# A change to a kernel

A Trainium2 kernel in raw Bass. Each change is traced through the code before it is run; then its result is given, and at the end why.

## The inputs

The reference program's inputs, by name, type and shape:

~~~text
L0_attn_inp: float32 [4, 2048, 512]
L0_attn_W_in: float32 [512, 2048]
L0_attn_conv_w: float32 [4, 1, 1024]
L0_attn_conv_b: float32 [1024]
L0_attn_W_x: float32 [1024, 32]
L0_attn_W_dt: float32 [1024, 1024]
L0_attn_b_dt: float32 [1024]
L0_attn_W_out: float32 [1024, 512]
L0_attn_A: float32 [1024, 16]
L0_attn_D: float32 [1024]
L0_ffn_W_r: float32 [512, 512]
L0_ffn_W_k: float32 [512, 512]
L0_ffn_W_v: float32 [512, 512]
L0_ffn_mu_r: float32 [512]
L0_ffn_mu_k: float32 [512]
~~~

## The kernel

This version passes the check below. Parts that the changes do not touch are left out, as marked.

~~~python
from contextlib import ExitStack
import concourse.bass as bass
from concourse import mybir
F32 = mybir.dt.float32
F32R = mybir.dt.float32r
ALU = mybir.AluOpType
ACT = mybir.ActivationFunctionType
P = 128
BATCH, SEQ, DM = 4, 2048, 512
DI, DS, KC = 1024, 16, 4
EPS = 1e-5
NB = DM // P
ND = DI // P
PAD_L, PAD_R = 1, 2
FT = 512
FJ = FT // P
FC = SEQ // FT
NX = FC
T = 256
TJ = T // P
TH = T + PAD_L + PAD_R
MC = SEQ // T
SG = 4
SD = 2
NG = DS // SG
NU = NG * ND
NC = 4
NH = 8
NM = 4
NL = 4
# ... lines 31 to 38 stand in the diff
    with ExitStack() as ctx:
        def sb(n, shape, dt=F32):
            return ctx.enter_context(nc.sbuf_tensor(f"{name}_{n}", shape, dt))
        def sem(n):
            return ctx.enter_context(nc.semaphore(f"{name}_{n}"))
# ... lines 44 to 59 stand in the diff
        ve = sb("ve", [P, 2, FJ])
        rstd = sb("rstd", [P, 2, FJ])
        shift2 = sb("shift2", [P, FJ])
        gain2 = sb("gain2", [P, FJ])
        mark = sb("mark", [P, 1])
        xhT = sb("xhT", [P, 2, NB, FT + 1])
        xr_hi = sb("xr_hi", [P, NB, FT], F32R)
        xr_lo = sb("xr_lo", [P, NB, FT], F32R)
        xk_hi = sb("xk_hi", [P, NB, FT], F32R)
        xk_lo = sb("xk_lo", [P, NB, FT], F32R)
        ka = sb("ka", [P, NB, FT])
        ka_hi = sb("ka_hi", [P, NB, FT], F32R)
# ... lines 72 to 87 stand in the diff
        s_st = sem("ln_chain")
        s_ve = sem("variance_ready")
        s_rs = sem("rstd_ready")
        s_hx = sem("hx_ready")
# ... lines 92 to 116 left out
        s_out = ahead.s_out if mixer else sem("out_stored")
        s_ht = ahead.s_ht if mixer else None
# ... lines 119 to 126 left out
        def over_chunks(eng, prologue, body):
            if prologue:
                prologue()
            with eng.Fori(0, BATCH - 1) as b:
                for c in range(FC):
                    body(b, c, FC * b + c, 0)
            for c in range(FC):
                body(BATCH - 1, c, FC * (BATCH - 1) + c, FC - c)
        def norms_before_2(i, left):
# ... lines 136 to 146 stand in the diff
                if c == NX - 1:
                    sp.wait_ge(s_wt, 3 * NB)
                sp.dma_start(x[c][:, :, :], x_v[c]).then_inc(s_x[c], 16)
            if mixer:
                for dst, src in ahead.vectors:
                    sp.dma_start(dst, src, allow_slow_non_contiguous=True).then_inc(ahead.s_wv, 16)
                sp.wait_ge(s_pad, 1)
                for b in range(BATCH):
# ... lines 155 to 162 stand in the diff
                    sp.wait_ge(s_out, 16 * i)
                    for half in range(2):
                        columns = slice(half * DI, (half + 1) * DI)
                        sp.dma_start(ahead.w_in[:, :, columns], ahead.w_in_dram[:, columns].rearrange(
                            "(f p) n -> p f n", p=P)).then_inc(s_wi, 16)
                    sp.wait_ge(s_ht, pads + 16 * i)
                    sp.dma_start(ahead.hT0[:, :, :], hT_pad[:, :, 0:TH]).then_inc(ahead.s_h0, 16)
                sp.wait_ge(s_xs if mixer else s_x1, i + 1)
# ... lines 171 to 176 stand in the diff
                    sp.dma_start(hT_pad[:, :, bass.ds(ROW * b + PAD_L + c * FT, FT)], h2T[:, :, 0:FT]).then_inc(s_ht, 16)
            over_chunks(sp, None, body)
            if not mixer:
                sp.wait_ge(s_out, 16 * BATCH * FC)
        @block.gpsimd
        def _(pool):
# ... lines 183 to 187 left out
            if mixer:
                nc.gpsimd.memset(zpad[:, :, :], 0.0).then_inc(s_pad, 1)
                nc.gpsimd.memset(mean_w[:, :], 1.0 / DM).then_inc(s_mw, 1)
# ... lines 191 to 211 left out
            def body(b, c, i, left):
                if left == 0 or left > 2:
                    shift(i + 2, c % 2)
                if mixer:
                    power(1, norms_before_2(i, left))
                if left == 0 or left > 3:
                    power(0, norms_before_2(i, left) + 1 if mixer else i + 3)
            over_chunks(pool, prologue, body)
        @block.scalar
        def _(act):
# ... lines 222 to 229 left out
            def copy_xhT(i, slot, seq_start):
# ... lines 231 to 234 left out
                else:
                    act.wait_ge(s_tc, NB * i)
                    nc.scalar.activation(xhT[:, slot, :, 0], xhT[:, 1 - slot, :, FT], ACT.Copy).then_inc(s_prev, 1)
                for f in range(NB):
                    act.wait_ge(s_t, NB * i + f + 1)
                    nc.scalar.activation(xhT[:, slot, f, 1:FT + 1], ps_t[f % 2][:, :], ACT.Copy).then_inc(s_tc, 1)
# ... lines 241 to 250 left out
            def copy_k(i, tiles=range(NB)):
                for d in tiles:
                    act.wait_ge(s_kr, 2 * NB * i + d + 1)
                    nc.scalar.activation(ka[:, d, :], ps_kr[d % 2][:, :], ACT.Relu).then_inc(s_kre, 1)
                    act.wait_ge(s_kre, 2 * NB * i + d + 1)
                    nc.scalar.activation(ka[:, d, :], ka[:, d, :], ACT.Square).then_inc(s_sq, 1)
                    act.wait_ge(s_sq, NB * i + d + 1)
                    nc.scalar.activation(ka_hi[:, d, :], ka[:, d, :], ACT.Copy).then_inc(s_relu, 1)
            def copy_r(i, tiles):
                if not (isinstance(i, int) and i == 0):
                    act.wait_ge(s_x1, i)
                for j in tiles:
                    act.wait_ge(s_kr, 2 * NB * i + NB + j + 1)
                    nc.scalar.activation(rt[:, j, :], ps_kr[j % 2][:, :], ACT.Tanh, scale=0.5).then_inc(s_kre, 1)
# ... lines 265 to 269 left out
            def add_second_norm(i, c):
                for j in range(FJ):
                    ins = nc.scalar.activation(x[c][:, j, :], x[c][:, j, :], ACT.Identity, bias=shift2[:, j:j + 1],
                                               scale=gain2[:, j:j + 1])
                ins.then_inc(s_xs, 1)
            def copy_h2T(i, blocks):
                for f in blocks:
                    act.wait_ge(s_t2, NB * i + f + 1)
                    nc.scalar.activation(h2T[:, f, 0:FT], ps_t[f % 2][:, :], ACT.Copy).then_inc(s_t2c, 1)
# ... lines 279 to 293 left out
            def body(b, c, i, left):
                if left == 0 or left > 2:
                    copy_xhT(i + 2, c % 2, c + 2 == FC)
                if left == 0 or left > 1:
                    copy_k(i + 1)
                if mixer:
                    second_norm(i, c)
                if left == 0 or left > 1:
                    copy_r(i + 1, range(2))
# ... lines 303 to 309 stand in the diff
                if left == 0 or left > 1:
                    copy_r(i + 1, range(2, FJ))
                if mixer:
                    copy_h2T(i, range(2, NB))
                    if left == 1:
                        add_second_norm(i, c)
                if left == 0 or left > 2:
                    high_xr(i + 2)
            over_chunks(act, prologue, body)
        @block.vector
        def _(dve):
            V = nc.vector
            def statistics(which, src, k):
                st = 2 * FJ * k
                for j in range(FJ):
                    V.bn_stats(out=stats[:, j, :], in_=src[:, j, :]).then_inc(s_st, 1)
                dve.wait_ge(s_st, st + FJ)
                V.memset(mark[:, :], 0.0)
                for j in range(FJ):
                    V.bn_aggr(out=mv[:, which, j, :], in_=stats[:, j, :]).then_inc(s_st, 1)
                dve.wait_ge(s_st, st + 2 * FJ)
                V.tensor_scalar(ve[:, which], mv[:, which, :, 1], EPS, None, ALU.add).then_inc(s_ve, 1)
# ... lines 332 to 338 left out
            def norm1(i, slot, k, nth):
                dve.wait_ge(s_x[slot], 16 * nth)
# ... lines 341 to 344 left out
            def mixed(i, slot, n, lo, hi, done, low):
# ... lines 346 to 353 left out
                for f in range(NB):
                    V.scalar_tensor_tensor(out=mix[:, f, :], in0=dsh[:, f, :], scalar=mu[:, n, f:f + 1],
                                           in1=xhT[:, slot, f, 0:FT], op0=ALU.mult, op1=ALU.add).then_inc(done, 1)
                dve.wait_ge(s_hi, 2 * i + 1 - n)
                V.tensor_tensor(lo[:, :, :], mix[:, :, :], hi[:, :, :].bitcast(F32), ALU.subtract).then_inc(low, 1)
# ... lines 359 to 367 left out
            def centre(half):
                for c in range(2 * half, 2 * half + 2):
                    dve.wait_ge(s_mean, c + 1)
                    for f in range(NB):
                        w = ahead.w_in[:, f, 512 * c:512 * (c + 1)]
                        ins = V.tensor_tensor(w, w, ps_kr[c % 2][:, :], ALU.subtract)
# ... lines 374 to 379 left out
            def first_mixed_k():
# ... lines 381 to 385 left out
                for f in range(NB):
                    dve.wait_ge(s_hi0, f + 1)
                    ins = V.tensor_tensor(xk_lo[:, f, :], mix[:, f, :], xk_hi[:, f, :].bitcast(F32), ALU.subtract)
# ... lines 389 to 401 left out
            def body(b, c, i, left):
                if mixer and left == 1:
                    centre(0)
                for j in range(FJ):
                    dve.wait_ge(s_v, FJ * i + j + 1)
                    dve.wait_ge(s_kre, 2 * NB * i + NB + j + 1)
                    V.scalar_tensor_tensor(out=rt[:, j, :], in0=rt[:, j, :], scalar=1.0, in1=ps_v[j][:, :],
                                           op0=ALU.add, op1=ALU.mult).then_inc(s_vt, 1)
                dve.wait_ge(s_vt, FJ * (i + 1))
                for j in range(FJ):
                    ins = V.scalar_tensor_tensor(out=x[c][:, j, :], in0=rt[:, j, :], scalar=0.25,
                                                 in1=x[c][:, j, :], op0=ALU.mult, op1=ALU.add)
                ins.then_inc(s_x1, 1)
                if mixer:
                    dve.wait_ge(s_x1, i + 1)
                    statistics(1, x[c], norms_before_2(i, left))
                    if not (isinstance(i, int) and i == 0):
                        dve.wait_ge(s_xs, i)
                    V.scalar_tensor_tensor(out=shift2[:, :], in0=mv[:, 1, :, 0], scalar=-1.0, in1=rstd[:, 1],
                                           op0=ALU.mult, op1=ALU.mult)
                    V.tensor_scalar(gain2[:, :], rstd[:, 1], 1.0, None, ALU.add).then_inc(s_nb, 1)
                if mixer and left == 1:
                    centre(1)
                if left == 0 or left > 1:
                    split_k(i + 1)
                if left == 0 or left > 2:
                    mixed_k(i + 2, c % 2)
                if left == 0 or left > 3:
                    nth = (b if c + 3 < FC else b + 1) + 1
                    norm1(i + 3, (c + 3) % NX, norms_before_2(i, left) + 1 if mixer else i + 3, nth)
                if left == 0 or left > 2:
                    mixed_r(i + 2, c % 2)
            over_chunks(dve, None, body)
        @block.tensor
        def _(pe):
            M = nc.tensor
            def turn_weights(nth, of=range(NB)):
                for g, n, c in groups(nth, of):
# ... lines 440 to 445 left out
                    for o in range(NB):
                        ins = M.transpose(ps_t[c % 2][:, o * P:(o + 1) * P],
                                          w_nat[n][:, o, c * P:(c + 1) * P], ident[:, :])
                    ins.then_inc(s_wt, 1)
            def turn(i, src, ready, done, copied_before, blocks=range(NB)):
                pe.wait_ge(ready, FJ * (i + 1))
                for f in blocks:
                    copied_before(f)
                    for j in range(FJ):
                        ins = M.transpose(ps_t[f % 2][:, j * P:(j + 1) * P], src[:, j, f * P:(f + 1) * P], ident[:, :])
# ... lines 456 to 481 left out
            def split_product(ps, terms):
                last = len(terms) - 1
                for n, (a_hi, a_lo, b_hi, b_lo) in enumerate(terms):
                    M.matmul(ps, a_hi, b_lo, start=(n == 0), stop=False)
                    M.matmul(ps, a_hi, b_hi, start=False, stop=False)
                    ins = M.matmul(ps, a_lo, b_hi, start=False, stop=(n == last))
                return ins
            def k_products(i, tiles=range(NB)):
                pe.wait_ge(s_xk, i + 1)
                for d in tiles:
                    bank_free(2 * NB * i + d, isinstance(i, int) and i == 0 and d < 2)
                    o = slice(d * P, (d + 1) * P)
                    ins = split_product(ps_kr[d % 2][:, :], [
                        (w_hi[:, 1, f, o], w_lo[:, 1, f, o], xk_hi[:, f, :], xk_lo[:, f, :]) for f in range(NB)])
                    ins.then_inc(s_kr, 1)
            def r_products(i, tiles=range(FJ)):
                pe.wait_ge(s_xr, i + 1)
                for j in tiles:
                    bank_free(2 * NB * i + NB + j, False)
                    t = slice(j * P, (j + 1) * P)
                    ins = split_product(ps_kr[j % 2][:, :], [
                        (xr_hi[:, f, t], xr_lo[:, f, t], w_hi[:, 0, f, :], w_lo[:, 0, f, :]) for f in range(NB)])
                    ins.then_inc(s_kr, 1)
            def v_products(i, c):
# ... lines 506 to 508 left out
                else:
                    pe.wait_ge(s_vt, FJ * i)
                for j in range(FJ):
                    t = slice(j * P, (j + 1) * P)
                    ins = split_product(ps_v[j][:, :], [
                        (ka_hi[:, d, t], ka_lo[:, d, t], w_hi[:, 2, d, :], w_lo[:, 2, d, :]) for d in range(NB)])
                    ins.then_inc(s_v, 1)
# ... lines 516 to 526 left out
            def w_in_means(half):
                for c in range(2 * half, 2 * half + 2):
                    if half:
                        pe.wait_ge(s_cen, c - 1)
                    for f in range(NB):
                        ins = M.matmul(ps_kr[c % 2][:, :], mean_w[:, :], ahead.w_in[:, f, 512 * c:512 * (c + 1)],
                                       start=(f == 0), stop=(f == NB - 1))
                    ins.then_inc(s_mean, 1)
            def body(b, c, i, left):
                if mixer and left == 1:
                    pe.wait_ge(s_wi, 16 * 2)
                    pe.wait_ge(s_mw, 1)
                    pe.wait_ge(s_kre, 2 * NB * BATCH * FC)
                    w_in_means(0)
                v_products(i, c)
                if mixer and left == 1:
                    w_in_means(1)
                if left == 0 or left > 2:
                    turn1(i + 2)
                if left == 0 or left > 1:
                    k_products(i + 1)
                    r_products(i + 1, range(2))
                if mixer:
                    turn2(i, range(2))
                if left == 0 or left > 1:
                    r_products(i + 1, range(2, FJ))
                if mixer:
                    turn2(i, range(2, NB))
# ... lines 555 to 561 stand in the diff
    with ExitStack() as ctx:
        def sb(n, shape):
            return ctx.enter_context(nc.sbuf_tensor(f"mx_{n}", shape, F32))
        def sem(n):
            return ctx.enter_context(nc.semaphore(f"mx_{n}"))
        ident = sb("ident", [P, P])
        w_in_sb, w_x_sb = ahead.w_in, ahead.w_x
        w_dt_sb = sb("w_dt", [P, ND, DI])
        w_out_sb = sb("w_out", [P, ND, DM])
        cw, cb, bdt, d_sb, a_sb = ahead.cw, ahead.cb, ahead.bdt, ahead.d, ahead.a
# ... lines 572 to 577 left out
        gy = sb("gy", [P, 2, ND, T])
        bs = sb("bs", [P, NG, SG, T])
# ... lines 580 to 584 left out
        xo = sb("xo", [P, TJ, DM])
        ps_y = [ctx.enter_context(nc.psum_tensor(f"mx_ps_y{n}", [P, 512], F32)) for n in range(2)]
        ps_da = [ctx.enter_context(nc.psum_tensor(f"mx_ps_da{n}", [P, SD, T], F32)) for n in range(NA)]
        ps_m = [ctx.enter_context(nc.psum_tensor(f"mx_ps_m{n}", [P, 512], F32)) for n in range(NP)]
# ... lines 589 to 592 left out
        s_ht = [ahead.s_h0, sem("hT_loaded1")]
        s_pi = sem("input_in_psum")
        s_pz = sem("gate_in_psum")
        s_pb = sem("bc_in_psum")
        s_pd = sem("dt_in_psum")
        s_po = sem("out_steps_summed")
        s_c0 = sem("conv_tap0")
        s_cv = sem("conv_steps")
        s_cq = sem("conv_ready")
# ... lines 602 to 607 left out
        s_rl = sem("dt_relu")
# ... lines 609 to 620 left out
        s_r = sem("sbuf_states_summed")
        s_zc = sem("z_copied")
        s_zs = sem("z_silu")
        s_yd = sem("yd_ready")
# ... lines 625 to 631 stand in the diff
        GATE_AT = [NG * b - 11 for b in range(ND)]
        BC_AT = [-10]
        DT_AT = [NG * b - 8 for b in range(ND)]
        U_SILU_AT = [2 * NG * k - NU - 3 for k in range(ND // 2)]
        Z_SILU_AT = [2 * NG * k - 3 for k in range(ND // 2)]
# ... lines 637 to 642 stand in the diff
        KEEP_LAG, PAIR_LAG, SUMC_LAG, SUM_LAG = 1, 3, 3, 4
        EARLIEST = IN_AT[0]
        DA_BANK = [p % NA for p in range(2 * NU - 1)] + [1]
# ... lines 646 to 652 stand in the diff
        def due_after(units, n, lag=0):
            return [b for b, at in enumerate(units) if at + lag == NU + n]
        def m_bank(b):
            return ps_m[b % 2]
        def in_bank(b):
            return ps_m[(b + 1) % 2]
        ps_c = ps_m[2]
        def over_chunks(eng, prologue, body, sequence=None, epilogue=None):
            if prologue:
                prologue()
            if sequence:
# ... lines 664 to 674 stand in the diff
        def _(sp):
            def load_hT(b, c, par):
                sp.dma_start(hT[par][:, :, :], hT_pad[:, :, bass.ds(ROW * b + T * c, TH)]).then_inc(s_ht[par], 16)
            def spread(g, dst, done, first):
                rows = bc_dram[first + SG * g:first + SG * (g + 1), :].rearrange("s t -> (s t)")
                sp.dma_start(dst[:, g].rearrange("p s t -> p (s t)"),
                             rows.unsqueeze(0).to_broadcast([P, SG * T])).then_inc(done[g], 16)
            def store_bc(i):
                sp.wait_ge(s_bc, 16 * (i + 1))
                sp.dma_start(bc_dram[:, :], bc[:, :]).then_inc(s_bcd, 16)
            def store_out(i):
                sp.wait_ge(s_o, TJ * (i + 1))
# ... lines 687 to 693 stand in the diff
                    sp.wait_ge(s_m1, NU * i + NU - NG + g + 1)
                    spread(g, bs, s_bl, 0)
                if not is0(i):
                    store_out(i - 1)
                for g in range(NG):
                    if g == 1 and not is0(i):
                        sp.wait_ge(s_out, 16 * i)
                    sp.wait_ge(s_m2, NU * i + NU - NG + g + 1)
                    sp.wait_ge(s_pr, NU * i + NU - NG + g + 1)
                    spread(g, cs, s_cl, DS)
                    if g == 1 and not is0(i):
                        sp.dma_start(xo[:, :, :], xs_v[i]).then_inc(s_x, 16)
            load_hT(0, 1, 1)
# ... lines 707 to 713 stand in the diff
            for g in range(NG):
                spread(g, bs, s_bl, 0)
                spread(g, cs, s_cl, DS)
            def last_pair(b):
                for par in range(2):
                    chunk(MC * b + MC - 2 + par, par, b + 1, par)
            for par in range(2):
                chunk(par, par, 0, 2 + par)
            with sp.Fori(1, MC // 2 - 1) as c2:
# ... lines 723 to 735 stand in the diff
            G.memset(ident[:, :], 0.0).then_inc(s_id, 1)
            pool.wait_ge(s_id, 1)
            G.affine_select(out=ident[:, :], in_=ident[:, :], compare_op=ALU.not_equal, fill=1.0,
                            base=0, pattern=[[-1, P]], channel_multiplier=1).then_inc(s_id, 1)
            def add_log(c, b):
                d = dl[:, b % NL, :]
                pool.wait_ge(s_sp, ND * c + (b + 1))
                G.tensor_tensor(d, d, en[:, b % 2, :], ALU.add).then_inc(s_dl, 1)
# ... lines 744 to 754 left out
            def body(i, par):
                for n in range(NU):
                    b, g = divmod(n, NG)
                    if g == 0:
                        pool.wait_ge(s_dl, ND * i + b + 1)
                        G.tensor_tensor(du[:, b % 2, :], dl[:, b % NL, :], u[:, par, b, :], ALU.mult).then_inc(s_du, 1)
                    if b == 0:
                        pool.wait_ge(s_bl[g], 16 * (i + 1))
                    if g == 0:
                        pool.wait_ge(s_du, ND * i + b + 1)
                    if not (is0(i) and n < NM):
                        pool.wait_ge(s_sc, 2 * NU * i + 2 * (n - NM + 1))
                    G.tensor_tensor(dbu[:, n % NM], bs[:, g], bcast(du[:, b % 2, :], SG), ALU.mult).then_inc(s_m1, 1)
                    if n >= PAIR_LAG:
                        times_c(i, n - PAIR_LAG)
                    elif not is0(i):
                        times_c(i - 1, NU + n - PAIR_LAG)
                    for bb, s in due(DT_AT, n, i, ADD):
                        add_log(i + s, bb)
# ... lines 774 to 779 left out
        def _(act):
            A = nc.scalar
            def silu_u(c, cp, k):
                q = u[:, cp, 2 * k:2 * k + 2, :]
                act.wait_ge(s_cq, ND * c + (2 * k + 2))
                A.activation(q, q, ACT.Silu).then_inc(s_u, 2)
            def copy_z(c, cp, b):
                act.wait_ge(s_pz, ND * c + (b + 1))
                if b == 0 and not (isinstance(c, int) and c < 2):
                    act.wait_ge(s_po, TJ * (c - 1))
                A.activation(gy[:, cp, b, :], m_bank(b)[:, 0:T], ACT.Copy).then_inc(s_zc, 1)
# ... lines 791 to 820 left out
            def keep_psum(i, p):
# ... lines 822 to 826 left out
                A.activation(hst[:, b, SG * g:SG * g + SD], ps_da[DA_BANK[p]][:, :, T - 1], ACT.Copy).then_inc(s_kd, 1)
# ... lines 828 to 855 left out
            def body(i, par):
                for n in range(NU):
# ... lines 858 to 860 left out
                    for half in range(2):
# ... lines 862 to 868 left out
                        for k in range(SD):
                            s = SG * g + SD * half + k
                            ins = A.activation(ps_da[DA_BANK[p]][:, k, :], dl[:, b % NL, :], ACT.Exp, scale=a_sb[:, b, s:s + 1])
                        ins.then_inc(s_da, 1)
# ... lines 873 to 877 left out
                    elif not is0(i):
                        keep(i - 1, NU + n - KEEP_LAG)
                    for bb, s in due(GATE_AT, n, i, ZCOPY):
                        copy_z(i + s, (par + s) % 2, bb)
                    for bb, s in due(BC_AT, n, i, COPY):
                        copy_bc(i + s)
                    for bb, s in due(DT_AT, n, i, EXP):
# ... lines 885 to 891 stand in the diff
                        for k, s in due(U_SILU_AT, n, i):
                            silu_u(i + s, (par + s) % 2, k)
                        A.preload_act_table_set("natural_log_exp_and_others")
            def epilogue():
                for n in range(NU):
                    if n < KEEP_LAG:
                        keep(LAST, NU + n - KEEP_LAG)
            over_chunks(act, prologue, body, None, epilogue)
        @block.vector
        def _(dve):
            V = nc.vector
            def weights():
                dve.wait_ge(s_wv, 16 * 6)
            def conv(c, cp, b, step):
                q = u[:, cp, b, :]
                if step == 0:
                    dve.wait_ge(s_pi, ND * c + (b + 1))
                    V.tensor_scalar(q, in_bank(b)[:, 0:T], cw[:, 0, b:b + 1], cb[:, b:b + 1],
                                    ALU.mult, ALU.add).then_inc(s_c0, 1)
# ... lines 911 to 915 left out
                V.scalar_tensor_tensor(out=q, in0=in_bank(b)[:, step:step + T], scalar=cw[:, step, b:b + 1],
                                       in1=q, op0=ALU.mult, op1=ALU.add).then_inc(s_cq if step == KC - 1 else s_cv, 1)
            def with_skip(c, cp, b):
                dve.wait_ge(s_r, NU * c + NG * (b + 1))
                V.scalar_tensor_tensor(out=ps_y[b % 2][:, 0:T], in0=u[:, cp, b, :], scalar=d_sb[:, b:b + 1],
                                       in1=ps_y[b % 2][:, 0:T], op0=ALU.mult, op1=ALU.add).then_inc(s_yd, 1)
            def gated(c, cp, b):
                q = gy[:, cp, b, :]
                dve.wait_ge(s_zs, ND * c + (b + 1))
                dve.wait_ge(s_yd, ND * c + (b + 1))
                V.tensor_tensor(q, ps_y[b % 2][:, 0:T], q, ALU.mult).then_inc(s_g, 1)
# ... lines 927 to 933 stand in the diff
                if k == 0:
                    dve.wait_ge(s_da, 2 * NU * i + (p + 1))
                s = SD * half + k
                da = ps_da[DA_BANK[p]][:, k, :]
                ins = V.tensor_tensor_scan(da if half == 0 else hp[:, n % NH, k, :], da, dbu[:, n % NM, s, :],
                                           hst[:, b, SG * g + s:SG * g + s + 1], ALU.mult, ALU.add)
                if k == SD - 1:
                    ins.then_inc(s_sc, 1)
# ... lines 942 to 957 left out
            def sequence(b):
                if not is0(b):
                    dve.wait_ge(s_st, NU * MC * b)
                    dve.wait_ge(s_kd, NU * MC * b)
                V.memset(hst[:, :, :], 0.0).then_inc(s_rst, 1)
                seq["now"] = b
# ... lines 964 to 973 left out
            def body(i, par):
                for n in range(NU):
                    if n == 0:
                        dve.wait_ge(s_rst, seq["now"] + 1)
                    if not is0(i):
                        dve.wait_ge(s_st, NU * i + (n + 1 - NU))
                        if n == 0:
                            dve.wait_ge(s_kd, NU * i - 2)
                        if n == NU - 2:
                            dve.wait_ge(s_kd, NU * i)
                    dve.wait_ge(s_m1, NU * i + (n + 1))
                    if not (is0(i) and n < NH):
                        dve.wait_ge(s_r, NU * i + (n - NH + 1))
                    scan(i, n, 0, 0)
                    scan(i, n, 0, 1)
                    scan(i, n, 1, 0)
                    times_c(i, n)
                    taps(i, par, n, 0)
                    scan(i, n, 1, 1)
                    taps(i, par, n, 1)
                    taps(i, par, n, 2)
                    finish(i, par, n)
                    taps(i, par, n, 3)
            def epilogue():
# ... lines 998 to 1007 stand in the diff
            M = nc.tensor
            def input_product(c, cp, b):
                if is0(c):
                    if b >= 2:
                        pe.wait_ge(s_cq, b - 1)
                elif not (isinstance(c, int) and c == 1 and b == 0):
                    pe.wait_ge(s_rl, ND * (c - 1) + b)
                if b == 0:
                    pe.wait_ge(s_ht[cp], 8 * (c - cp) + 16)
                for f in range(NB):
                    ins = M.matmul(in_bank(b)[:, 0:TH], w_in_sb[:, f, b * P:(b + 1) * P], hT[cp][:, f, :],
# ... lines 1019 to 1025 stand in the diff
                ins.then_inc(s_pz, 1)
            def bc_product(c, cp):
                if not (isinstance(c, int) and c < 2):
                    pe.wait_ge(s_o, TJ * (c - 1))
                pe.wait_ge(s_u, ND * (c + 1))
                for k in range(ND):
                    ins = M.matmul(ps_c[0:2 * DS, 0:T], w_x_sb[:, k, :], u[:, cp, k, :],
                                   start=(k == 0), stop=(k == ND - 1))
                ins.then_inc(s_pb, 1)
            def dt_product(c, cp, b):
                pe.wait_ge(s_zc, ND * c + (b + 1))
                pe.wait_ge(s_u, ND * (c + 1))
                for k in range(ND):
                    ins = M.matmul(m_bank(b)[:, 0:T], w_dt_sb[:, k, b * P:(b + 1) * P], u[:, cp, k, :],
                                   start=(k == 0), stop=(k == ND - 1))
                ins.then_inc(s_pd, 1)
            def out_product(c, cp, j, bs):
                if bs[0] == 0 and j == 0:
                    pe.wait_ge(s_bc, 16 * (c + 2))
                elif bs[0] == 0:
                    pe.wait_ge(s_o, TJ * c + j)
# ... lines 1047 to 1052 stand in the diff
            def sum_psum_states(c, n):
                b, g = divmod(n, NG)
                if g == 0 and (b >= 2 or not is0(c)):
                    pe.wait_ge(s_g, ND * c + (b - 1))
                pe.wait_ge(s_m2, NU * c + (n + 1))
                for k in range(SD):
                    ins = M.matmul(ps_y[b % 2][:, 0:T], ident[:, :], hc[:, n % NC, k, :],
                                   start=(g == 0 and k == 0), stop=False, skip_group_check=True)
                ins.then_inc(s_rc, 1)
            def sum_states(c, n):
                b, g = divmod(n, NG)
                pe.wait_ge(s_pr, NU * c + (n + 1))
                for k in range(SG - SD):
                    ins = M.matmul(ps_y[b % 2][:, 0:T], ident[:, :], hp[:, n % NH, k, :],
                                   start=False, stop=(g == NG - 1 and k == SG - SD - 1), skip_group_check=True)
                ins.then_inc(s_r, 1)
            def prologue():
# ... lines 1070 to 1077 left out
                    for b, c in due_before(BC_AT, n):
                        pe.wait_ge(s_wv, 16 * 6)
                        bc_product(c, c)
                pe.wait_ge(s_id, 2)
# ... lines 1082 to 1087 stand in the diff
                    for b, s in due(BC_AT, n, i):
                        bc_product(i + s, (par + s) % 2)
                    for b, s in due(DT_AT, n, i):
                        dt_product(i + s, (par + s) % 2, b)
                    for b, s in due(GATE_AT, n, i):
                        gate_product(i + s, (par + s) % 2, b)
                    for b, s in due(IN_AT, n, i):
                        input_product(i + s, (par + s) % 2, b)
                    if n >= SUM_LAG:
                        sum_states(i, n - SUM_LAG)
                    elif not is0(i):
                        sum_states(i - 1, NU + n - SUM_LAG)
                    if n >= SUMC_LAG:
                        sum_psum_states(i, n - SUMC_LAG)
# ... lines 1102 to 1115 stand in the diff
        def sb(n, shape):
            return ctx.enter_context(nc.sbuf_tensor(f"mx_{n}", shape, F32))
        def sem(n):
            return ctx.enter_context(nc.semaphore(f"mx_{n}"))
# ... lines 1120 to 1123 left out
        self.cw = sb("cw", [P, KC, ND])
# ... lines 1125 to 1133 left out
            (self.a[:, :, :], a_mat.rearrange("(f p) n -> p f n", p=P)),
            (self.w_x[:, :, :], w_x.rearrange("(f p) n -> p f n", p=P)),
        )
        self.s_wv = sem("vectors_loaded")
# ... lines 1138 to 1143 stand in the diff
        return self.w_in[:, n, :].rearrange("p (f t) -> p f t", f=NB)
# ... lines 1145 to 1157 stand in the diff
def kernel(**inputs):
    import numpy as np
    import concourse.bacc as bacc
# ... lines 1161 to 1171 left out
~~~

## The check

Each version is built for the chip and then run in the instruction-level simulator with its race detector on. The run must end, and the outputs must be finite and agree with the reference within bounds. A version can fail by a data race, a semaphore race, a deadlock, NaN or inf, wrong values, a read of memory that it has not written, or a refusal by the build. The simulator fills memory that was never written with NaN and refuses most reads of bytes that still belong to an earlier tile.

## Change 1, to the kernel above

~~~diff
--- before.py
+++ after.py
@@ -31,8 +31,7 @@
 NA = 3
 NP = 3
 ROW = SEQ + PAD_L + PAD_R
-TAIL = T + TH
-def ffn_phase(nc, name, x_in, w_r, w_k, w_v, mu_r, mu_k, out, hT_pad=None, ahead=None):
+def ffn_phase(nc, name, x_in, w_r, w_k, w_v, mu_r, mu_k, out, ahead, hT_pad=None):
     mixer = hT_pad is not None
     x_v = x_in.rearrange("b (c j p) d -> (b c) p j d", c=FC, p=P)
     out_v = out.rearrange("b (c j p) d -> (b c) p j d", c=FC, p=P)
@@ -44,16 +43,15 @@
         ident = sb("ident", [P, P])
         w_hi = sb("w_hi", [P, 3, NB, DM], F32R)
         w_lo = sb("w_lo", [P, 3, NB, DM], F32R)
-        mu = sb("mu", [P, 2, NB])
+        mu = sb("mu", [P, 2, NB]) if mixer else ahead.mu
         half = sb("half", [P, FJ])
         if mixer:
             x = [ahead.tokens(0)] + [sb(f"x{n}", [P, FJ, DM]) for n in range(1, NX)]
             hx, dsh, mix = ahead.tokens(1), ahead.channels(2), ahead.channels(3)
             mean_w = sb("mean", [P, P])
         else:
-            x = [sb(f"x{n}", [P, FJ, DM]) for n in range(NX)]
-            hx = sb("hx", [P, FJ, DM])
-            dsh = sb("dsh", [P, NB, FT])
+            x = [ahead.tokens(0)] + [sb(f"x{n}", [P, FJ, DM]) for n in range(1, NX)]
+            hx, dsh = ahead.tokens(2), ahead.channels(3)
             mix = sb("mix", [P, NB, FT])
         stats = sb("stats", [P, FJ, 6])
         mv = sb("mv", [P, 2, FJ, 2])
@@ -72,16 +70,20 @@
         ka_lo = sb("ka_lo", [P, NB, FT], F32R)
         rt = sb("rt", [P, FJ, DM])
         h2 = sb("h2", [P, FJ, DM]) if mixer else None
-        h2T = sb("h2T", [P, NB, TAIL]) if mixer else None
+        h2T = sb("h2T", [P, NB, FT]) if mixer else None
         zpad = h2T
-        w_nat = (rt[:, :, :], ka[:, :, :], x[NX - 1][:, :, :])
+        w_nat = (rt[:, :, :], ka[:, :, :] if mixer else ahead.tokens(1), x[NX - 1][:, :, :])
         ps_kr = [ctx.enter_context(nc.psum_tensor(f"{name}_ps_kr{n}", [P, 512], F32)) for n in range(2)]
         ps_v = [ctx.enter_context(nc.psum_tensor(f"{name}_ps_v{n}", [P, 512], F32)) for n in range(FJ)]
         ps_t = [ctx.enter_context(nc.psum_tensor(f"{name}_ps_t{n}", [P, 512], F32)) for n in range(2)]
         s_id = sem("ident_made")
-        s_w = [sem(f"weight_loaded{n}") for n in range(3)]
-        s_mu = sem("mu_loaded")
-        s_x = [sem(f"x_loaded{n}") for n in range(NX)]
+        s_mu = sem("mu_loaded") if mixer else ahead.s_mu
+        if mixer:
+            s_w = [sem(f"weight_loaded{n}") for n in range(3)]
+            s_x = [sem(f"x_loaded{n}") for n in range(NX)]
+        else:
+            s_w = [sem("weight_loaded0"), ahead.s_wk, sem("weight_loaded2")]
+            s_x = [ahead.s_x0] + [sem(f"x_loaded{n}") for n in range(1, NX)]
         s_wt = sem("weight_transposed")
         s_wh = sem("weight_high_ready")
         s_wc = sem("weight_split")
@@ -136,11 +138,12 @@
             return 2 * i + 3 - {1: 2, 2: 1}.get(left, 0)
         @block.sync
         def _(sp):
-            sp.dma_start(x[0][:, :, :], x_v[0]).then_inc(s_x[0], 16)
-            sp.dma_start(w_nat[1], w_k.rearrange("(o p) c -> p o c", p=P)).then_inc(s_w[1], 16)
-            for n, m in enumerate((mu_r, mu_k)):
-                sp.dma_start(mu[:, n, :], m.rearrange("(o p) -> p o", p=P),
-                             allow_slow_non_contiguous=True).then_inc(s_mu, 16)
+            if mixer:
+                sp.dma_start(x[0][:, :, :], x_v[0]).then_inc(s_x[0], 16)
+                sp.dma_start(w_nat[1], w_k.rearrange("(o p) c -> p o c", p=P)).then_inc(s_w[1], 16)
+                for n, m in enumerate((mu_r, mu_k)):
+                    sp.dma_start(mu[:, n, :], m.rearrange("(o p) -> p o", p=P),
+                                 allow_slow_non_contiguous=True).then_inc(s_mu, 16)
             sp.dma_start(w_nat[0], w_r.rearrange("(o p) c -> p o c", p=P)).then_inc(s_w[0], 16)
             sp.dma_start(w_nat[2], w_v.rearrange("(o p) c -> p o c", p=P)).then_inc(s_w[2], 16)
             for c in range(1, NX):
@@ -155,8 +158,7 @@
                     sp.dma_start(hT_pad[:, :, b * ROW:b * ROW + PAD_L], zpad[:, :, 0:PAD_L],
                                  allow_slow_non_contiguous=True).then_inc(s_ht, 16)
                     sp.dma_start(hT_pad[:, :, (b + 1) * ROW - PAD_R:(b + 1) * ROW], zpad[:, :, 0:PAD_R]).then_inc(s_ht, 16)
-                sp.dma_start(hT_pad[:, :, BATCH * ROW:], zpad[:, :, :]).then_inc(s_ht, 16)
-            pads = (2 * BATCH + 1) * 16 if mixer else 0
+            pads = 2 * BATCH * 16 if mixer else 0
             def body(b, c, i, left):
                 if mixer and left == 2:
                     sp.wait_ge(s_xr, BATCH * FC)
@@ -171,6 +173,8 @@
                 sp.dma_start(out_v[i], x[c][:, :, :]).then_inc(s_out, 16)
                 if left == 0:
                     sp.wait_ge(s_out, 16 * (i + 1))
+                    if not mixer and c == 0:
+                        sp.wait_ge(ahead.s_x2, 16 * BATCH * MC)
                     sp.dma_start(x[c][:, :, :], x_v[i + NX]).then_inc(s_x[c], 16)
                 if mixer:
                     sp.wait_ge(s_t2c, NB * (i + 1))
@@ -303,7 +307,7 @@
                 if mixer:
                     if left != 1:
                         add_second_norm(i, c)
-                    act.wait_ge(s_ht, (2 * BATCH + 1) * 16 + 16 * i)
+                    act.wait_ge(s_ht, 2 * BATCH * 16 + 16 * i)
                     copy_h2T(i, range(2))
                 if left == 0 or left > 2:
                     high_xk(i + 2)
@@ -555,7 +559,7 @@
             over_chunks(pe, prologue, body)
 def bcast(ap, n):
     return ap.unsqueeze(1).to_broadcast([ap.shape[0], n, ap.shape[1]])
-def mixer_phase(nc, hT_pad, xs_in, ahead, w_dt, w_out, bc_dram, out):
+def mixer_phase(nc, hT_pad, xs_in, ahead, w_dt, w_out, w_k, mu_r, mu_k, bc_dram, out):
     xs_v = xs_in.rearrange("b (c j p) d -> (b c) p j d", c=MC, p=P)
     out_v = out.rearrange("b (c j p) d -> (b c) p j d", c=MC, p=P)
     LAST = BATCH * MC - 1
@@ -625,7 +629,7 @@
         s_g = sem("gated")
         s_x = sem("xs_loaded")
         s_o = sem("out_ready")
-        s_out = sem("out_stored")
+        s_out = ahead.s_x2
         s_rst = sem("state_zeroed")
         block = ctx.enter_context(nc.Block())
         IN_AT = [NG * b - NU - 9 for b in range(ND)]
@@ -637,6 +641,7 @@
         YG_AT = [NG * b + NG + 5 for b in range(ND)]
         OUT_AT = [NU + 2, NU + 3, NU + 6, NU + 7, NU + 11, NU + 14, NU + 15, NU + 18]
         OUT_PARTS = len(OUT_AT) // TJ
+        LAST_OUT_AT = [24, 26]
         EVAC_AT = [NU + 9, NU + 20]
         TAPS, ZCOPY, COPY = 1, 1, 2
         RELU, EXP, LOG, ADD = 2, 2, 3, 4
@@ -646,7 +651,7 @@
         def is0(i):
             return isinstance(i, int) and i == 0
         def due(units, n, i, lag=0):
-            shifts = (2, 1, 0) if is0(i) else (2, 1, 0, -1)
+            shifts = [s for s in (2, 1, 0, -1) if not isinstance(i, int) or 0 <= i + s <= LAST]
             return [(b, s) for s in shifts for b, at in enumerate(units) if at + lag == n - NU * s]
         def due_before(units, n, lag=0):
             return [(b, c) for c in (1, 0) for b, at in enumerate(units) if at + lag + NU * c == n]
@@ -664,11 +669,15 @@
                 sequence(0)
             for c in range(MC):
                 body(c, c % 2)
-            with eng.Fori(1, BATCH) as b:
+            with eng.Fori(1, BATCH - 1) as b:
                 if sequence:
                     sequence(b)
                 for c in range(MC):
                     body(MC * b + c, c % 2)
+            if sequence:
+                sequence(BATCH - 1)
+            for c in range(MC):
+                body(MC * (BATCH - 1) + c, c % 2)
             if epilogue:
                 epilogue()
         @block.sync
@@ -687,7 +696,8 @@
                 sp.dma_start(out_v[i], xo[:, :, :]).then_inc(s_out, 16)
             def chunk(i, par, b_next, c_next):
                 sp.wait_ge(s_pz, ND * (i + 1))
-                load_hT(b_next, c_next, par)
+                if not (isinstance(i, int) and i + 2 > LAST):
+                    load_hT(b_next, c_next, par)
                 store_bc(i + 1)
                 sp.wait_ge(s_bcd, 16 * (i + 2))
                 for g in range(NG):
@@ -707,7 +717,7 @@
             sp.dma_start(w_dt_sb[:, :, :], w_dt.rearrange("(f p) n -> p f n", p=P)).then_inc(s_wdt, 16)
             sp.dma_start(w_out_sb[:, :, :], w_out.rearrange("(f p) n -> p f n", p=P)).then_inc(s_wo, 16)
             sp.wait_ge(ahead.s_out, 16 * BATCH * FC)
-            sp.wait_ge(ahead.s_ht, (2 * BATCH + 1) * 16 + 16 * BATCH * FC)
+            sp.wait_ge(ahead.s_ht, 2 * BATCH * 16 + 16 * BATCH * FC)
             sp.dma_start(xo[:, :, :], xs_v[0]).then_inc(s_x, 16)
             store_bc(0)
             sp.wait_ge(s_bcd, 16)
@@ -723,13 +733,23 @@
                 for par in range(2):
                     chunk(2 * c2 + par, par, 0, 2 * c2 + 2 + par)
             last_pair(0)
-            with sp.Fori(1, BATCH) as b:
+            with sp.Fori(1, BATCH - 1) as b:
                 with sp.Fori(0, MC // 2 - 1) as c2:
                     for par in range(2):
                         chunk(MC * b + 2 * c2 + par, par, b, 2 * c2 + 2 + par)
                 last_pair(b)
+            for c in range(MC - 1):
+                chunk(MC * (BATCH - 1) + c, c % 2, BATCH - 1, c + 2)
+            sp.wait_ge(s_pz, ND * (LAST + 1))
+            sp.dma_start(ahead.tokens(0), out.rearrange("b (c j p) d -> (b c) p j d", c=FC, p=P)[0]).then_inc(ahead.s_x0, 16)
+            sp.dma_start(ahead.tokens(1), w_k.rearrange("(o p) c -> p o c", p=P)).then_inc(ahead.s_wk, 16)
+            for n, m in enumerate((mu_r, mu_k)):
+                sp.dma_start(ahead.mu[:, n, :], m.rearrange("(o p) -> p o", p=P),
+                             allow_slow_non_contiguous=True).then_inc(ahead.s_mu, 16)
+            store_out(LAST - 1)
+            sp.wait_ge(s_out, 16 * LAST)
+            sp.dma_start(xo[:, :, :], xs_v[LAST]).then_inc(s_x, 16)
             store_out(LAST)
-            sp.wait_ge(s_out, 16 * (LAST + 1))
         @block.gpsimd
         def _(pool):
             G = nc.gpsimd
@@ -885,7 +905,7 @@
                         exp_neg(i + s, bb)
                     for bb, s in due(DT_AT, n, i, LOG):
                         log(i + s, bb)
-                    if due(U_SILU_AT, n, i):
+                    if due(Z_SILU_AT, n, i):
                         A.preload_act_table_set("silu_and_others")
                         for k, s in due(Z_SILU_AT, n, i):
                             silu_z(i + s, (par + s) % 2, k)
@@ -927,7 +947,8 @@
             def residual(c, j):
                 dve.wait_ge(s_po, TJ * c + (j + 1))
                 dve.wait_ge(s_x, 16 * (c + 1))
-                V.tensor_tensor(xo[:, j, :], ps_c[:, :], xo[:, j, :], ALU.add).then_inc(s_o, 1)
+                ps = ps_m[j] if isinstance(c, int) and c == LAST else ps_c
+                V.tensor_tensor(xo[:, j, :], ps[:, :], xo[:, j, :], ALU.add).then_inc(s_o, 1)
             def scan(i, n, half, k):
                 b, g = divmod(n, NG)
                 p = 2 * n + half
@@ -998,10 +1019,9 @@
                 for n in range(NU):
                     for b in due_after(YG_AT, n):
                         with_skip(LAST, LAST % 2, b)
-                    for j in due_after(EVAC_AT, n):
-                        residual(LAST, j)
-                    for b in due_after(YG_AT, n):
                         gated(LAST, LAST % 2, b)
+                for j in range(TJ):
+                    residual(LAST, j)
             over_chunks(dve, prologue, body, sequence, epilogue)
         @block.tensor
         def _(pe):
@@ -1019,7 +1039,10 @@
                                    start=(f == 0), stop=(f == NB - 1))
                 ins.then_inc(s_pi, 1)
             def gate_product(c, cp, b):
-                pe.wait_ge(s_cq, ND * (c + 1) + b)
+                if isinstance(c, int) and c == LAST and b > 0:
+                    pe.wait_ge(s_rl, ND * c + b - 1)
+                else:
+                    pe.wait_ge(s_cq, ND * (c + 1) + b)
                 for f in range(NB):
                     ins = M.matmul(m_bank(b)[:, 0:T], w_in_sb[:, f, DI + b * P:DI + (b + 1) * P], hT[cp][:, f, PAD_L:PAD_L + T],
                                    start=(f == 0), stop=(f == NB - 1))
@@ -1047,6 +1070,15 @@
                 pe.wait_ge(s_g, ND * c + (bs[-1] + 1))
                 for b in bs:
                     ins = M.matmul(ps_c[:, :], gy[:, cp, b, j * P:(j + 1) * P], w_out_sb[:, b, :],
+                                   start=(b == 0), stop=(b == ND - 1), skip_group_check=True)
+                if bs[-1] == ND - 1:
+                    ins.then_inc(s_po, 1)
+            def last_out_product(j, bs):
+                if bs[0] == 0:
+                    pe.wait_ge(s_rl, ND * (LAST + 1))
+                pe.wait_ge(s_g, ND * LAST + (bs[-1] + 1))
+                for b in bs:
+                    ins = M.matmul(ps_m[j][:, :], gy[:, LAST % 2, b, j * P:(j + 1) * P], w_out_sb[:, b, :],
                                    start=(b == 0), stop=(b == ND - 1), skip_group_check=True)
                 if bs[-1] == ND - 1:
                     ins.then_inc(s_po, 1)
@@ -1082,6 +1114,10 @@
                 pe.wait_ge(s_wo, 16)
             def body(i, par):
                 for n in range(NU):
+                    if isinstance(i, int) and i == LAST and n in LAST_OUT_AT:
+                        k = LAST_OUT_AT.index(n)
+                        for j in range(TJ):
+                            last_out_product(j, range(2 * k, 2 * k + 2))
                     for part, s in due(OUT_AT, n, i):
                         j, k = divmod(part, OUT_PARTS)
                         out_product(i + s, (par + s) % 2, j, range(ND // OUT_PARTS * k, ND // OUT_PARTS * (k + 1)))
@@ -1102,14 +1138,18 @@
                     elif not is0(i):
                         sum_psum_states(i - 1, NU + n - SUMC_LAG)
             def epilogue():
-                for n in range(NU):
-                    for part in due_after(OUT_AT, n):
-                        j, k = divmod(part, OUT_PARTS)
-                        out_product(LAST, LAST % 2, j, range(ND // OUT_PARTS * k, ND // OUT_PARTS * (k + 1)))
-                    if n < SUM_LAG:
-                        sum_states(LAST, NU + n - SUM_LAG)
+                for n in range(SUM_LAG):
+                    if n == 2:
+                        for j in range(TJ):
+                            last_out_product(j, range(4, 6))
+                    if n == 3:
+                        for j in range(TJ):
+                            last_out_product(j, range(6, 7))
+                    sum_states(LAST, NU + n - SUM_LAG)
                     if n < SUMC_LAG:
                         sum_psum_states(LAST, NU + n - SUMC_LAG)
+                for j in range(TJ):
+                    last_out_product(j, range(7, 8))
             over_chunks(pe, prologue, body, None, epilogue)
 class Ahead:
     def __init__(self, nc, ctx, w_in, conv_w, conv_b, w_x, b_dt, d_vec, a_mat):
@@ -1138,6 +1178,11 @@
         self.s_out = sem("xs_stored")
         self.s_ht = sem("hT_stored")
         self.s_h0 = sem("hT_loaded0")
+        self.mu = self.cw[:, 0, :].rearrange("p (n f) -> p n f", n=2)
+        self.s_mu = sem("mu_loaded")
+        self.s_x2 = sem("x2_stored")
+        self.s_x0 = sem("first_x_loaded")
+        self.s_wk = sem("k_weight_loaded")
     def tokens(self, n):
         return self.w_in[:, n, :].rearrange("p (j d) -> p j d", j=FJ)
     def channels(self, n):
@@ -1145,13 +1190,13 @@
 def program(nc, inp, w_in, conv_w, conv_b, w_x, w_dt, b_dt, w_out, a_mat, d_vec, w_r, w_k, w_v, mu_r, mu_k, out):
     xs = nc.dram_tensor("xs_scratch", (BATCH, SEQ, DM), F32).ap()
     x2 = nc.dram_tensor("x2_scratch", (BATCH, SEQ, DM), F32).ap()
-    hT_pad = nc.dram_tensor("hT_scratch", (P, NB, BATCH * ROW + TAIL), F32).ap()
+    hT_pad = nc.dram_tensor("hT_scratch", (P, NB, BATCH * ROW), F32).ap()
     bc_dram = nc.dram_tensor("bc_scratch", (2 * DS, T), F32).ap()
     with ExitStack() as ctx:
         ahead = Ahead(nc, ctx, w_in, conv_w, conv_b, w_x, b_dt, d_vec, a_mat)
-        ffn_phase(nc, "f1", inp, w_r, w_k, w_v, mu_r, mu_k, xs, hT_pad, ahead)
-        mixer_phase(nc, hT_pad, xs, ahead, w_dt, w_out, bc_dram, x2)
-    ffn_phase(nc, "f2", x2, w_r, w_k, w_v, mu_r, mu_k, out)
+        ffn_phase(nc, "f1", inp, w_r, w_k, w_v, mu_r, mu_k, xs, ahead, hT_pad)
+        mixer_phase(nc, hT_pad, xs, ahead, w_dt, w_out, w_k, mu_r, mu_k, bc_dram, x2)
+        ffn_phase(nc, "f2", x2, w_r, w_k, w_v, mu_r, mu_k, out, ahead)
 _INS = ["L0_attn_inp", "L0_attn_W_in", "L0_attn_conv_w", "L0_attn_conv_b", "L0_attn_W_x", "L0_attn_W_dt",
         "L0_attn_b_dt", "L0_attn_W_out", "L0_attn_A", "L0_attn_D", "L0_ffn_W_r", "L0_ffn_W_k", "L0_ffn_W_v",
         "L0_ffn_mu_r", "L0_ffn_mu_k"]
~~~

### Trace

1. Hunks in order.
 - `TAIL` goes; `ffn_phase` takes `ahead` always.
 - f2's `mu`, `x[0]`, `hx`, `dsh` and `w_nat[1]` move into `ahead` (`cw` row 0, `w_in` rows 0, 2, 3, 1).
 - `h2T` shrinks to FT columns.
 - f2 takes `s_mu`, `s_wk` and `s_x0` from `ahead`, and its first loads are skipped.
 - The tail pad store goes; pads count 2·BATCH·16.
 - f2 waits `ahead.s_x2` before reloading `x[0]`.
 - In the mixer, `s_out` becomes `s_x2`, `due` drops chunks past LAST, and the last batch is unrolled.
 - SP's tail is rewritten: early loads for f2, and no final `s_out` wait.
 - The silu condition uses `Z_SILU_AT`.
 - LAST's output product uses `ps_m[0]` and `ps_m[1]`; LAST's gate waits `s_rl`.
 - `hT_pad` is BATCH·ROW wide, and f2 runs inside the `ahead` context.

2. Pads. ROW = 2051 and TH = 259. The last load is b=3, c=7: 3·2051 + 1792 + 259 = 4·2051, exactly the new end. The count 128 appears in `pads`, in the ScalarE wait and in the mixer's `2 * BATCH * 16 + 16 * BATCH * FC`. Eight pad stores supply 128, so all three agree.

3. Unrolling. Chunks 0–7 are static, the Fori covers b = 1, 2 (chunks 8–23), and 24–31 are static integers. In the Fori, shift 2 reaches 25 at most, so the unfiltered symbolic case is legal. On SP, `last_pair(2)` loads batch 3's chunks 0 and 1. `chunk(24+c)` loads c+2 up to 7 at i=29, and i=30 skips. The count `8 * (c - cp) + 16` is still met for c=31.

4. Which waits relied on the vanished chunks 32 and 33? `gate_product` wanted `ND * (c + 1) + b`; for LAST with b>0 that needs chunk 32, hence the new branch. `out_product` wanted `s_bc` at 16·(c+2); LAST no longer calls it. Chunk 30's out product needs 16·32, which LAST's own bc supplies. The other printed waits of LAST (`s_u`, `s_zc`, `s_bl`, `s_x`) name its own chunk or earlier ones. Lines 862–868, 873–877 and 942–957 are left out.

5. Is the new gate wait enough for its bank? Gate b writes `ps_m[b % 2]`. Its last users are dt b−2, read by the relu, and LAST's input products, read by conv. `s_rl >= ND*c + b - 1` covers relus 0..b−2. For b=1 it reads 248, all of chunk 30. Gate 0 still waits `s_cq` 256, so every conv of LAST has finished, and later gates follow it on PE. Relu completion is what `input_product` already uses to reclaim the same bank. No collision remains there.

6. Silu condition. U units are −35, −27, −19, −11 and Z units −3, 5, 13, 21; both fall at n = 29, 5, 13, 21 modulo 32. At i=LAST, U is empty while Z fires at 5, 13, 21 with shift 0. At i=30, n=29, Z fires for LAST with shift 1. The old test would have dropped LAST's z silus; the new one keeps them. No U is lost, because wherever U is due Z is due too.

7. LAST's out product. At n=24 PE waits `s_rl` 256. dt 7 is issued at n=20 and its relu comes at lag 2, before ScalarE needs anything from PE's unit 24. Gates end at n=17, and no input or bc product follows, so `ps_m[0]` and `ps_m[1]` hold only the two groups. The start flag at b=0 clears only its own bank, as the Trainium skill's PSUM page states, and the `ps_y` groups sit in other banks.

8. Can PE block itself on `s_g`? At n=24, b=0,1 (gated at 9 and 13). At n=26, b=3 is gated at 21 and needs `s_r` through state 15, issued at unit 19. Epilogue n=2 needs b=5, gated at 29, states through 23 at unit 27. Epilogue n=3 needs b=6, states through 27, issued at unit 31. b=7 needs state 31, issued just before the final product. Every producer precedes its wait.

9. VectorE epilogue. `gated` waits `s_yd` after `with_skip`. `residual(LAST, j)` reads `ps_m[j]` after `s_po` 62+j+1; products finish j=0 then j=1, in order on PE. It also needs `s_x` 512. SP reaches that load after `s_pz` 256 (PE n=17), `s_o` 62 (residual of chunk 30 at n=20) and `s_out` 496. None of these needs LAST's residual, so no cycle forms.

10. Early loads. `s_pz` 256 means all gates are done, and through gate 0's `s_cq` all convs. So `w_in` rows 0 and 1 and `cw[:, 0, :]` have no reader left. The `x2` source rows 0–511 are chunks 0 and 1; `chunk(30)` already waited `s_out` 480. The `ahead.mu` view is [P, 2, 4] over eight elements, which matches the DMA and the pointer scalars.

11. f2 reads. `s_x0` 16, `s_wk` 16 and `s_mu` 32 come from these DMAs alone. x_v[1..3] are chunks 2–7, long stored. x_v[4] is read only after `s_x2` 512, at i=0, c=0, and later loads follow on SP. f2's five views use distinct rows.

12. With `sp.wait_ge(s_out, 16 * (LAST + 1))` gone, does the last store still read `xo` while f2 overwrites it? f2 from `ahead`'s end: ident 512, w_hi/w_lo 49152, half 16, x 24576, mix 8192, small tiles about 260, xhT 16416, four xr/xk 32768, ka three 24576, rt 8192: about 164,660 B. In the mixer, `xo` is the last SBUF tensor. Before it, from printed shapes and index uses: ident, w_dt and w_out 49664, hT 4144, u 16384, hst 512, dl 4096, en and du 4096, gy 16384, bs and cs 32768, dbu 16384, hp 16384, hc 8192, bc 1024: about 170,030 B. `xo` starts about 5 KiB above f2's end, so f2 does not touch it under stacked allocation. Some declarations are left out, so this is inferred, though those sizes plus `ahead`'s 38,672 and `xo` total about 212,800, within the about 208 KiB of SBUF. The store's semaphore lives in `ahead`, so it is not recycled either.

13. Other DMAs at the mixer's end: bc stores were awaited, spreads and the xs load were consumed. f2 totals about 203,300 B with `ahead`, so it fits.

14. No fault found. The riskiest access is the unfinished read of `xo` across the phase border, closed by its address above f2 and by `sp.wait_ge(ahead.s_x2, 16 * BATCH * MC)` for the DRAM side. The forecast is a pass, the doubt lying in omitted lines and the inferred layout.

Verdict before the run: it passes the check (chance of passing: 83 in 100).

### Result

The version passed the check. It also gave the right result on a Trainium2 chip.

## Why change 1 passed

A near version failed with a data race:

~~~text
PsumBankConflict: PSUM bank conflict (core 0): PE WRITE(mx_ps_m0) and the earlier DVE READ(mx_ps_m0) both use PSUM bank 5, partitions 0-31, and nothing orders them: the earlier instruction is DVE instruction #7275 and engine PE is only synchronized with DVE instructions through #7258.
[cut]
~~~

From that version to this one:

~~~diff
--- before.py
+++ after.py
@@ -1040,5 +1040,5 @@
                 ins.then_inc(s_pi, 1)
             def gate_product(c, cp, b):
-                if isinstance(c, int) and c == LAST:
+                if isinstance(c, int) and c == LAST and b > 0:
                     pe.wait_ge(s_rl, ND * c + b - 1)
                 else:
~~~

The easiest place to break is LAST's gate 0. `input_product` for b=7 writes `in_bank(7)`, which is `ps_m[0]`, and VectorE's four conv taps read it there. Gate 0 then writes `m_bank(0)`, the same bank: input 7 falls at n=19 of chunk 30 and gate 0 at n=21. What keeps it right is `b > 0`, which sends gate 0 to `pe.wait_ge(s_cq, ND * (c + 1) + b)`. That is 8·32 = 256, so every conv of LAST has finished.

The near version lacked `b > 0`, so gate 0 waited `s_rl` for 248+0−1 = 247. Input 7 had already waited for that value, `ND * (c - 1) + b` = 240+7, so the wait ordered nothing on VectorE. The message fits: PE writes `mx_ps_m0` after a DVE read at #7275, ordered only through #7258. The pair is likely gate 0 against a conv tap of block 7.

Gates 1 to 7 cannot wait for chunk 32, which `due` no longer makes. Gate 0's 256 covers the convs, and `ND * c + b - 1` covers the relu of dt b−2.

The PSUM skill page decides the case: two engines on one bank and quadrant must be ordered by a semaphore.

The trace in hindsight. The forecast was right. Step 5 decided it: it kept gate 0 on `s_cq` 256 and counted the relus for the later gates. Step 14 ranked the `xo` read as the riskiest access, whereas the near version's run shows gate 0's bank as a place where it breaks. Step 12's layout rested on left-out declarations; its sums recount to 164,660 and 170,032 bytes. The pass shows that the checker found neither an `xo` race nor an overfull SBUF, but it does not confirm the exact layout.

To carry over. When the last trip of a loop gets its own wait because later trips are gone, check for the first tile which engine last read the bank. Check also that the new semaphore counts that reader, and not a value the same queue has already waited for.
